# A change to a kernel

A Trainium2 kernel in raw Bass. Each change is traced through the code before it is run; then its result is given, and at the end why.

## The inputs

From the reference program:

~~~python
kernel_name = 'mk_metaformer_d2_conv_nchw96_09e4d5'
~~~

The reference program's inputs, by name, type and shape:

~~~text
x: float32 [2, 96, 256, 256]
L0_conv_qkv_w: float32 [288, 96]
L0_conv_qkv_b: float32 [288]
L0_conv_proj_w: float32 [96, 96]
L0_conv_proj_b: float32 [96]
L0_conv_rel_height: float32 [23, 16]
L0_conv_rel_width: float32 [23, 16]
L0_ffn_W1: float32 [384, 96]
L0_ffn_b1: float32 [384]
L0_ffn_W2: float32 [96, 384]
L0_ffn_b2: float32 [96]
L1_conv_f_w: float32 [96, 96]
L1_conv_f_b: float32 [96]
L1_conv_v_w: float32 [96, 96]
L1_conv_v_b: float32 [96]
L1_conv_proj_w: float32 [96, 96]
L1_conv_proj_b: float32 [96]
L1_conv_sim_alpha: float32 [1]
L1_conv_sim_beta: float32 [1]
L1_ffn_W1: float32 [384, 96]
L1_ffn_b1: float32 [384]
L1_ffn_W2: float32 [96, 384]
L1_ffn_b2: float32 [96]
~~~

## The kernel

This version passes the check below. Parts that the changes do not touch are left out, as marked.

~~~python
from contextlib import ExitStack
import numpy as np
import concourse.bass as bass
from concourse import mybir
ALU = mybir.AluOpType
ACT = mybir.ActivationFunctionType
AX = mybir.AxisListType
F32 = mybir.dt.float32
I32 = mybir.dt.int32
F16 = mybir.dt.float16
F8 = mybir.dt.float8e5
BATCH, C, SIDE = 2, 96, 256
# ... lines 13 to 20 left out
STRIPS = QS_ // WS
# ... lines 22 to 28 left out
TILES = NW // 2
HID = 4 * C
NK = HID // 128
# ... lines 32 to 34 left out
PROW = C + 1
# ... lines 36 to 40 left out
        self.sem, self.count = sem, count
    def at(self, step, k):
        return step * self.count + (k + 1)
def build(nc, x, tok, consts, out):
    with ExitStack() as ctx:
        def sb(name, shape, dt=F32):
            return ctx.enter_context(nc.sbuf_tensor(name, shape, dt))
        def signal(name, count):
            return Signal(ctx.enter_context(nc.semaphore(name)), count)
        def semaphore(name):
            return ctx.enter_context(nc.semaphore(name))
        stream = sb("stream", [128, STRIPS * TILES, C])
# ... lines 53 to 81 left out
        x1 = sb("x1", [128, TILES, C])
# ... lines 83 to 92 left out
        mr = sb("mr", [128, TILES, 2])
# ... lines 94 to 143 left out
        xn2s = [xn2, shifted[:, :, :, :].rearrange("p b i k -> p (b i k)")[:, 0:TILES * PROW].rearrange(
            "p (t c) -> p t c", c=PROW)]
        x1s = [x1, probs[:, :, :, :].rearrange("p b i n -> p (b i n)")[:, 0:TILES * C].rearrange(
# ... lines 147 to 152 left out
        wq_m = stream[0:C, :, :].rearrange("p t c -> p (t c)")[:, 0:NQW * NH * 32]
# ... lines 154 to 170 left out
        squared = signal("squared", 4)
        var_ready = signal("var_ready", 4)
        newton_x = signal("newton_x", 11)
        rstd_spread = signal("rstd_spread", 4)
        normed = signal("normed", 4)
        k_ready = signal("k_ready", 4)
        k_stored = signal("k_stored", 4)
        k_loaded = semaphore("k_loaded")
        xt_ready = signal("xt_ready", 2)
        win_ready = signal("win_ready", 4)
        rest_ready = signal("rest_ready", 4)
        v_ready = signal("v_ready", 8)
        v_stored = signal("v_stored", 8)
        v_masked = signal("v_masked", 4)
        q_ready = signal("q_ready", 6)
        q_stored = signal("q_stored", 6)
        s_ready = signal("s_ready", TILES)
        max_ready = signal("max_ready", TILES)
        s_shifted = signal("s_shifted", TILES)
        flip_ready = signal("flip_ready", 2 * TILES)
        exp_ready = signal("exp_ready", 2 * TILES)
        pv_ready = signal("pv_ready", TILES)
        sums_ready = signal("sums_ready", 2)
        heads_ready = signal("heads_ready", 2)
        heads_flip = signal("heads_flip", 2)
        heads_t_ready = signal("heads_t_ready", 2)
        proj_ready = signal("proj_ready", 2)
        res_loaded = semaphore("res_loaded")
        stream_saved = signal("stream_saved", 2)
        ln1_bn = signal("ln1_bn", 2)
        newton_c = signal("newton_c", 11)
        xn2_ready = signal("xn2_ready", 1)
        pool_ready = signal("pool_ready", 1)
        pool_saved = signal("pool_saved", 1)
        fill = [flipped[:, e, :] for e in range(2)]
        x1_ready = signal("x1_ready", 2)
        ffn_bn = signal("ffn_bn", 4)
        newton_f = signal("newton_f", 11)
        z_ready = signal("z_ready", 2)
        zt_flip = signal("zt_flip", 2)
        zt_ready = signal("zt_ready", 2)
        h_ready = signal("h_ready", 2 * NK)
        h_evac = signal("h_evac", 2 * NK)
        h_biased = signal("h_biased", 2 * NK)
        h_quant = signal("h_quant", 2 * NK)
        y_ready = signal("y_ready", 2)
# ... lines 217 to 223 stand in the diff
        feat_ready = signal("feat_ready", 2)
        fsq_ready = signal("fsq_ready", 2)
        dots_ready = signal("dots_ready", 2)
        norm2_ready = signal("norm2_ready", 3)
        newton_n = signal("newton_n", 10)
        cos_ready = signal("cos_ready", 1)
        sig_ready = signal("sig_ready", 1)
        win_step = signal("win_step", 5)
        simw_ready = signal("simw_ready", 1)
        simw_saved = signal("simw_saved", 1)
        gather_ready = signal("gather_ready", 1)
        gather_added = signal("gather_added", 1)
        c_loaded = signal("c_loaded", 2)
        c_bn = signal("c_bn", 3)
        newton_z = signal("newton_z", 11)
        st_flip = signal("st_flip", 2)
        st_ready = signal("st_ready", 2)
        mix_ready = signal("mix_ready", 2)
        out_flip = signal("out_flip", 2)
        out_evac = signal("out_evac", 2)
        out_stored = semaphore("out_stored")
        centre_pe = signal("centre_pe", 3)
        centre_dve = signal("centre_dve", 7)
        newton_q = signal("newton_q", 10)
        agg_pe = signal("agg_pe", 2)
        agg_dve = signal("agg_dve", 4)
        phase_done = semaphore("phase_done")
        const_loaded = semaphore("const_loaded")
        layer1_loaded = semaphore("layer1_loaded")
        setup_dve = semaphore("setup_dve")
        gate = semaphore("gate")
        setup_cast = semaphore("setup_cast")
        wq_psum = semaphore("wq_psum")
        wq_stored = semaphore("wq_stored")
        ENGINES = 5
        def phase_end(eng, q, k):
            eng.drain().then_inc(phase_done, 1)
            eng.wait_ge(phase_done, q * (3 * ENGINES) + (k + 1) * ENGINES)
            eng.sem_inc(gate, 1)
        n_const = len(consts) - 4
        n_wq = NQW * NH * 32 // 512
        block = ctx.enter_context(nc.Block())
        @block.sync
        def _(sp):
            def load(dst, name, done=const_loaded):
# ... lines 269 to 298 left out
            sp.sem_inc(out_stored, 16)
            def load_x(n, q, s):
                sp.wait_ge(centred.sem, centred.at(n, 0))
                sp.sem_inc(gate, 1)
                sp.dma_start(x_flat[0:C, :], x[q, 0:C, bass.ds(s * (WS * PADW), STRIP)]
                             ).then_inc(x_loaded, 16)
                sp.dma_start(x_flat[C:PROW, :], x[q, C:PROW, bass.ds(s * (WS * PADW), STRIP)]
                             ).then_inc(x_loaded, 16)
            def load_keys(n):
                sp.wait_ge(k_stored.sem, k_stored.at(n, 4))
                sp.wait_ge(s_ready.sem, s_ready.at(n, 0))
                sp.sem_inc(gate, 1)
# ... lines 311 to 315 left out
            def load_residual(n, f, q, s):
                sp.wait_ge(x1_ready.sem, x1_ready.at(f, 0))
                sp.sem_inc(gate, 1)
                sp.wait_ge(s_ready.sem, s_ready.at(n, 2))
                sp.sem_inc(gate, 1)
                sp.dma_start(x_tok[:, :, :].rearrange("p t c -> p (t c)"), tok[q, s, :, :]
                             ).then_inc(res_loaded, 16)
            with sp.Fori(0, QUADS) as q:
                load_x(q * STRIPS, q, 0)
                with sp.Fori(0, STRIPS - 1) as s:
# ... lines 326 to 332 left out
                with sp.Fori(0, STRIPS) as s:
                    sp.wait_ge(out_evac.sem, out_evac.at(q * STRIPS + s, 2))
                    sp.sem_inc(gate, 1)
                    sp.dma_start(out[q, :, bass.ds(s * WS, WS), :], out_s).then_inc(out_stored, 16)
                sp.wait_ge(out_stored, (q + 1) * (16 * STRIPS) + 16)
                sp.sem_inc(gate, 1)
# ... lines 339 to 341 left out
        def _(pe):
            mm = nc.tensor.matmul
            def setup():
                for sig in (mean_ready, var_ready, rstd_spread, k_ready, v_ready, q_ready, s_ready,
                            flip_ready, pv_ready, heads_flip, proj_ready, pool_ready, zt_flip, h_ready,
                            y_ready, ft_flip, feat_ready, gather_ready, st_flip, mix_ready, out_flip,
                            centre_pe, agg_pe):
                    pe.sem_inc(sig.sem, 1)
# ... lines 350 to 393 left out
            def make_queries(n, i):
# ... lines 395 to 399 left out
                if g == 0:
                    pe.wait_ge(xt_ready.sem, xt_ready.at(n, p + 1))
# ... lines 402 to 413 left out
            def make_main(n, i, dst):
                pe.wait_ge(win_ready.sem, win_ready.at(n, i + 1))
# ... lines 416 to 419 left out
            def make_rest(n, i, dst):
                pe.wait_ge(rest_ready.sem, rest_ready.at(n, i + 1))
# ... lines 422 to 428 left out
            def attend(n, f, ahead, b1, b2):
                def scores(p):
# ... lines 431 to 436 left out
                    pe.sem_inc(gate, 1)
# ... lines 438 to 467 left out
                def weigh(p):
# ... lines 469 to 472 left out
                    if p % 2 == 0:
                        pe.wait_ge(v_stored.sem, v_stored.at(n, p + 2))
                        pe.wait_ge(v_masked.sem, v_masked.at(n, p // 2 + 1))
# ... lines 476 to 490 left out
                def flip_heads(b):
# ... lines 492 to 501 left out
                    pe.sem_inc(gate, 1)
# ... lines 503 to 587 left out
            def flip_z(f, u):
                pe.wait_ge(z_ready.sem, z_ready.at(f, u + 1))
                if u == 1:
                    pe.wait_ge(zt_ready.sem, zt_ready.at(f, 1))
                pe.sem_inc(gate, 1)
# ... lines 593 to 596 left out
            def hidden(f, layer, i):
# ... lines 598 to 604 left out
                pe.sem_inc(gate, 1)
                mm(hidden_bank[i % 2], w1q[layer][:, k * 128:(k + 1) * 128], z8t[:, u, :],
                   start=True, stop=True).then_inc(h_ready.sem, 1)
            def output(f, layer, u, dst):
# ... lines 609 to 612 left out
                pe.sem_inc(gate, 1)
# ... lines 614 to 619 left out
            def pool(n):
                pe.wait_ge(xn2_ready.sem, xn2_ready.at(n, 1))
# ... lines 622 to 639 left out
            def centres(q):
# ... lines 641 to 650 left out
                pe.sem_inc(gate, 1)
            def features(m, xn2_m):
                for u in range(2):
                    pe.wait_ge(bn_ready.sem, bn_ready.at(m, 1))
                    pe.wait_ge(ft_ready.sem, ft_ready.at(m, u))
                    for j in range(4):
                        last = nc.tensor.transpose(misc[0:PROW, j * 128:(j + 1) * 128],
                                                   xn2_m[:, 4 * u + j, :], ident[:, :])
                    last.then_inc(ft_flip.sem, 1)
                for u in range(2):
                    pe.wait_ge(ft_ready.sem, ft_ready.at(m, u + 1))
                    pe.wait_ge(fsq_ready.sem, fsq_ready.at(m, 0))
                    pe.wait_ge(dots_ready.sem, dots_ready.at(m, 0))
# ... lines 664 to 667 left out
            def gather(m, xn2_m):
                pe.wait_ge(simw_ready.sem, simw_ready.at(m, 1))
                pe.wait_ge(gather_added.sem, gather_added.at(m, 0))
                for t in range(TILES):
                    last = mm(pv[0:PROW, 0:EM], xn2_m[:, t, :], simw[:, t, 0:EM],
                              start=(t == 0), stop=(t == TILES - 1))
                last.then_inc(gather_ready.sem, 1)
            def mixing(q):
# ... lines 676 to 683 left out
                pe.sem_inc(gate, 1)
            def flip_sims(m, before, u):
                pe.wait_ge(c_loaded.sem, c_loaded.at(m, 2))
                if u == 0:
                    pe.wait_ge(out_evac.sem, out_evac.at(before, 0))
# ... lines 689 to 699 left out
            def flip_out(m, f):
                for u in range(2):
                    pe.wait_ge(x2_ready.sem, x2_ready.at(f, u + 1))
# ... lines 703 to 706 left out
            def step_b(m, p, after):
                if after:
                    features(m + 1, xn2s[1 - p])
                gather(m, xn2s[p])
            def step_c(m, f, before, after):
# ... lines 712 to 715 left out
                if before:
# ... lines 717 to 719 left out
                if after:
# ... lines 721 to 723 left out
            def cluster(m, f, before):
                for u in range(2):
                    flip_sims(m, before, u)
# ... lines 727 to 729 left out
            with pe.Fori(0, QUADS) as q:
# ... lines 731 to 749 left out
                features(first, xn2s[0])
                step_b(first, 0, True)
                with pe.Fori(0, STRIPS // 2 - 1) as s:
                    m = q * STRIPS + 2 * s
                    step_b(m + 1, 1, True)
                    step_b(m + 2, 0, True)
                step_b(first + (STRIPS - 1), 1, False)
# ... lines 757 to 763 left out
                with pe.Fori(0, STRIPS // 2 - 2) as s:
# ... lines 765 to 772 left out
        def _(act):
            run = nc.scalar.activation
            def setup():
                for sig in (squared, k_stored, v_stored, q_stored, exp_ready, heads_t_ready, zt_ready,
                            h_evac, h_quant, y_evac, ft_ready, fsq_ready, sig_ready, st_ready, out_evac):
                    act.sem_inc(sig.sem, 1)
# ... lines 779 to 800 left out
            def store_rest(n, i, src):
                act.wait_ge(v_ready.sem, v_ready.at(n, 2 * i + 2))
                act.wait_ge(v_masked.sem, v_masked.at(n, max(i - 1, 0)))
# ... lines 804 to 876 left out
            def store_z(f, u):
                act.wait_ge(zt_flip.sem, zt_flip.at(f, u + 1))
                act.sem_inc(gate, 1)
# ... lines 880 to 884 left out
            def quantise(f, i):
                act.wait_ge(h_biased.sem, h_biased.at(f, i + 1))
                act.wait_ge(y_ready.sem, y_ready.at(f, 0))
                act.sem_inc(gate, 1)
                run(h8[:, i % NK, i // NK, :], h16[:, i % 4, :], ACT.Copy, saturate=False
                    ).then_inc(h_quant.sem, 1)
            def output(f, u, src):
                act.wait_ge(y_ready.sem, y_ready.at(f, u + 1))
                act.wait_ge(x2_ready.sem, x2_ready.at(f, 0))
# ... lines 894 to 927 left out
            def step_b(m, after):
                if after:
                    flip_features(m + 1)
                similarity(m)
                if after:
                    square_features(m + 1)
            def step_c(m, f, before, after):
# ... lines 935 to 941 left out
                if before:
# ... lines 943 to 945 left out
                if after:
# ... lines 947 to 960 left out
            with act.Fori(0, QUADS) as q:
# ... lines 962 to 970 left out
                with act.Fori(1, STRIPS - 1) as s:
# ... lines 972 to 976 left out
                step_b(first, True)
                with act.Fori(0, STRIPS // 2 - 1) as s:
                    m = q * STRIPS + 2 * s
                    step_b(m + 1, True)
                    step_b(m + 2, True)
                step_b(first + (STRIPS - 1), False)
                phase_end(act, q, 1)
                f0 = q * (2 * STRIPS) + STRIPS
                for k in range(2):
                    for u in range(2):
                        mix(first + k, u)
                step_c(first, f0, False, True)
                with act.Fori(0, STRIPS // 2 - 2) as s:
                    m, f = q * STRIPS + 2 * s, q * (2 * STRIPS) + (2 * s + STRIPS)
                    step_c(m + 1, f + 1, True, True)
                    step_c(m + 2, f + 2, True, True)
                for k in (STRIPS - 3, STRIPS - 2, STRIPS - 1):
                    step_c(first + k, f0 + k, True, k == STRIPS - 3)
                finish(first + (STRIPS - 1))
                phase_end(act, q, 2)
        @block.vector
        def _(dve):
            V = nc.vector
            def rsqrt_seed(newton, parts, cols, at=0):
                v, y = (t[0:parts, at:at + cols] for t in (rs_v, rs_y))
                V.tensor_scalar(y.bitcast(I32), v.bitcast(I32), -0.5, MAGIC, ALU.mult, ALU.add
                                ).then_inc(newton.sem, 1)
            def newton_step(step, parts, cols, newton, k, at=0, final=None):
                v, a, b, y = (t[0:parts, at:at + cols] for t in (rs_v, rs_a, rs_b, rs_y))
                dve.wait_ge(newton.sem, newton.at(step, k))
                V.scalar_tensor_tensor(a, y, -0.5, y, ALU.mult, ALU.mult).then_inc(newton.sem, 1)
                dve.wait_ge(newton.sem, newton.at(step, k + 1))
                V.tensor_tensor(b, a, v, ALU.mult).then_inc(newton.sem, 1)
                dve.wait_ge(newton.sem, newton.at(step, k + 2))
                V.scalar_tensor_tensor(y if final is None else final, b, 1.5, y, ALU.add, ALU.mult
                                       ).then_inc(newton.sem, 1)
            def rsqrt(step, parts, cols, newton, base, final=None):
                rsqrt_seed(newton, parts, cols)
                for i in range(3):
                    newton_step(step, parts, cols, newton, base + 1 + 3 * i,
                                final=final if i == 2 else None)
            def cast_weights(layer):
                last = V.tensor_copy(w1q[layer][:, :], w1f[:, :], saturate=False)
                last = V.tensor_copy(w2q[layer][:, :, :], w2f[:, :, :], saturate=False)
                last = V.tensor_copy(b1e[:, :], b1f[:, :], saturate=False)
                V.tensor_copy(b2e[:, :], b2f[:, :], saturate=False).then_inc(setup_cast, 1)
                dve.wait_ge(setup_cast, 2 * layer + 1)
                V.tensor_copy(b1q[layer][:, :], b1e[:, :])
                V.tensor_copy(b2q[layer][:, :], b2e[:, :]).then_inc(setup_cast, 1)
                dve.wait_ge(setup_cast, 2 * layer + 2)
# ... lines 1027 to 1033 stand in the diff
                V.memset(flipped[:, :, :], 0.0)
                V.memset(heads_t[:, :], 1.0)
                V.memset(vmain[:, :, :, :], 1.0)
                V.memset(xn2[:, :, :], 1.0)
                V.memset(simw[:, :, :], 1.0)
                V.memset(pool_w[:, :], 1.0 / (QS_ // 2) ** 2)
                dve.wait_ge(const_loaded, 16 * n_const)
                V.tensor_copy(ident8[:, :], ident[:, :], saturate=False)
                V.tensor_copy(vrest[:, :, :, DH], vmask[:, None, :].to_broadcast([C, NW, NH]))
                cast_weights(0)
                dve.wait_ge(layer1_loaded, 64)
                cast_weights(1)
                V.tensor_copy(wfa[:, 0:C], wft[:, :]).then_inc(setup_dve, 1)
            def centre_x(n, c):
                if c == 0:
                    dve.wait_ge(q_ready.sem, q_ready.at(n, 0))
                    dve.wait_ge(win_ready.sem, win_ready.at(n, 0))
                    dve.wait_ge(xt_ready.sem, xt_ready.at(n, 0))
                dve.wait_ge(mean_ready.sem, mean_ready.at(n, c + 1))
                V.tensor_tensor(xn_flat[0:PROW, c * CH:(c + 1) * CH],
                                x_flat[0:PROW, c * CH:(c + 1) * CH], work[c % 2][0:PROW, 0:CH],
                                ALU.subtract).then_inc(centred.sem, 1)
            def variance(n):
                dve.wait_ge(var_ready.sem, var_ready.at(n, 4))
                V.tensor_scalar(rs_v[0:VT, 0:16], misc[0:VT, 0:16], 1e-6, None, ALU.add
                                ).then_inc(newton_x.sem, 1)
            def normalise_x(n, c):
                dve.wait_ge(rstd_spread.sem, rstd_spread.at(n, c + 1))
                V.tensor_tensor(xn_flat[0:C, c * CH:(c + 1) * CH],
                                xn_flat[0:C, c * CH:(c + 1) * CH],
                                work[spread_bank[c]][0:C, 0:CH], ALU.mult).then_inc(normed.sem, 1)
            def attend(n, f, ahead, b1, slot):
                def normalise(b):
                    dve.wait_ge(pv_ready.sem, pv_ready.at(n, 4 * b + 4))
                    groups = pv[:, 0:4 * NH * VC].rearrange("p (a d) -> p a d", d=VC)
                    V.reciprocal(sums_inv[:, :], groups[:, :, DH]).then_inc(sums_ready.sem, 1)
                    dve.wait_ge(sums_ready.sem, sums_ready.at(n, b + 1))
                    dve.wait_ge(heads_flip.sem, heads_flip.at(n, b))
                    V.tensor_tensor(heads_out[:, :, :, :].rearrange("p t i d -> p (t i) d"),
                                    groups[:, :, 0:DH],
                                    sums_inv[:, :, None].to_broadcast([128, 4 * NH, DH]), ALU.mult
                                    ).then_inc(heads_ready.sem, 1)
                def residual(b):
                    dve.wait_ge(proj_ready.sem, proj_ready.at(n, b + 1))
                    dve.wait_ge(res_loaded, n * 16 + 16)
                    V.tensor_tensor(x1[:, 4 * b:4 * b + 4, :], x_tok[:, 4 * b:4 * b + 4, :],
                                    misc[:, 0:4 * C].rearrange("p (t c) -> p t c", c=C), ALU.add
                                    ).then_inc(x1_ready.sem, 1)
                for p in range(TILES):
# ... lines 1083 to 1088 left out
                    V.tensor_tensor(shifted_r[:, p % 2, :, :].rearrange("p (e g) k -> p e g k", e=2),
                                    sc[:, :, :, MAIN:NKEY],
                                    maxes[:, p % 2, :, :, None].to_broadcast([128, 2, NG, REST]),
                                    ALU.subtract)
                    V.tensor_tensor(shifted[:, p % 2, :, :].rearrange("p (e g) k -> p e g k", e=2),
                                    sc[:, :, :, 0:MAIN],
                                    maxes[:, p % 2, :, :, None].to_broadcast([128, 2, NG, MAIN]),
                                    ALU.subtract).then_inc(s_shifted.sem, 1)
# ... lines 1097 to 1114 left out
                    if p == 6:
# ... lines 1116 to 1118 left out
                        if b1:
                            dve.wait_ge(stream_saved.sem, stream_saved.at(n - 1, 0))
# ... lines 1121 to 1136 left out
            def ffn_stats(n, f, u):
                dve.wait_ge(x1_ready.sem, x1_ready.at(f, u + 1))
                for t in range(4 * u, 4 * u + 4):
                    last = V.bn_stats(bn6[:, t, :], x1[:, t, :])
                last.then_inc(ffn_bn.sem, 1)
                dve.wait_ge(ffn_bn.sem, ffn_bn.at(n, 2 * u + 1))
                dve.sem_inc(gate, 1)
# ... lines 1144 to 1146 left out
            def ffn_normalise(n, f):
                dve.wait_ge(ffn_bn.sem, ffn_bn.at(n, 4))
                V.tensor_scalar(rs_v[:, 0:TILES], mv[:, :, 1], 1e-5, None, ALU.add
                                ).then_inc(newton_f.sem, 1)
                dve.wait_ge(newton_f.sem, newton_f.at(n, 1))
                rsqrt(n, 128, TILES, newton_f, 1)
                dve.wait_ge(newton_f.sem, newton_f.at(n, 11))
                dve.wait_ge(zt_flip.sem, zt_flip.at(f, 0))
                dve.sem_inc(gate, 1)
                for t in range(TILES):
                    last = V.tensor_scalar(z8[:, t, :], x1[:, t, :], mv[:, t, 0:1], rs_y[:, t:t + 1],
                                           ALU.subtract, ALU.mult, saturate=False)
                    if t % 4 == 3:
                        last.then_inc(z_ready.sem, 1)
            def hidden(f, layer, i):
                dve.wait_ge(h_evac.sem, h_evac.at(f, i + 1))
                V.tensor_scalar(h16[:, i % 4, :], h16[:, i % 4, :],
                                b1q[layer][:, i % NK:i % NK + 1], 0.0, ALU.add, ALU.max
                                ).then_inc(h_biased.sem, 1)
            def output(f, layer, u, x1=x1):
                dve.wait_ge(y_evac.sem, y_evac.at(f, u + 1))
                V.tensor_tensor(y16[:, u, :, :], y16[:, u, :, :],
                                b2q[layer][:, None, :].to_broadcast([128, 4, C]), ALU.add
                                ).then_inc(y_biased.sem, 1)
                dve.wait_ge(y_biased.sem, y_biased.at(f, u + 1))
                V.tensor_tensor(x2[:, 4 * u:4 * u + 4, :], x1[:, 4 * u:4 * u + 4, :],
                                y16[:, u, :, :], ALU.add).then_inc(x2_ready.sem, 1)
            def next_stats(n, f):
                dve.wait_ge(x2_ready.sem, x2_ready.at(f, 2))
# ... lines 1176 to 1178 left out
            def pool_stats(n):
                dve.wait_ge(ln1_bn.sem, ln1_bn.at(n, 1))
                dve.sem_inc(gate, 1)
# ... lines 1182 to 1187 left out
                dve.wait_ge(newton_c.sem, newton_c.at(n, 1))
                dve.wait_ge(stream_saved.sem, stream_saved.at(n, 0))
                V.tensor_copy(mr[:, :, 0], mv_c[:, :, 0])
                rsqrt(n, 128, TILES, newton_c, 1, final=mr[:, :, 1])
            def pool_save(n, s):
                dve.wait_ge(pool_ready.sem, pool_ready.at(n, 1))
                V.tensor_copy(pool_parts[:, bass.ds(s, 1), :], misc[0:PROW, 0:2].rearrange(
                    "p (a b) -> p a b", a=1)).then_inc(pool_saved.sem, 1)
            def strip(n, f, ahead, b1, slot):
                attend(n, f, ahead, b1, slot)
                if not ahead:
                    for i in range(2 * NK):
                        hidden(f, 0, i)
                    dve.wait_ge(stream_saved.sem, stream_saved.at(n, 0))
                    for u in range(2):
                        output(f, 0, u)
                    next_stats(n, f)
                    pool_stats(n)
                    pool_save(n - 1, STRIPS - 2)
                    pool_save(n, STRIPS - 1)
            def centres(q):
                half = STRIPS // 2
                V.tensor_reduce(pooled[:, :, :],
                                pool_parts[:, :, :].rearrange("p (r s) c -> p r c s", s=half),
                                AX.X, ALU.add).then_inc(centre_dve.sem, 1)
                dve.wait_ge(centre_pe.sem, centre_pe.at(q, 1))
                V.tensor_copy(centre[:, :], misc[0:C, 0:M1]).then_inc(centre_dve.sem, 1)
                dve.wait_ge(centre_dve.sem, centre_dve.at(q, 2))
                V.tensor_tensor(centre_sq[:, :], centre[:, :], centre[:, :], ALU.mult
                                ).then_inc(centre_dve.sem, 1)
                dve.wait_ge(centre_pe.sem, centre_pe.at(q, 2))
                V.tensor_scalar(rs_v[0:C, 0:M1], misc[0:C, 8:8 + M1], 1e-24, None, ALU.max
                                ).then_inc(centre_dve.sem, 1)
                dve.wait_ge(centre_dve.sem, centre_dve.at(q, 4))
                rsqrt(q, C, M1, newton_q, 0)
                dve.wait_ge(newton_q.sem, newton_q.at(q, 10))
                V.tensor_tensor(centre_n[:, :], centre[:, :], rs_y[0:C, 0:M1], ALU.mult
                                ).then_inc(centre_dve.sem, 1)
                dve.wait_ge(centre_dve.sem, centre_dve.at(q, 5))
                V.tensor_tensor(centre_b[:, :, :], headmask[:, :, :],
                                centre_n[:, None, :].to_broadcast([C, E1, M1]), ALU.mult
                                ).then_inc(centre_dve.sem, 1)
                dve.wait_ge(centre_pe.sem, centre_pe.at(q, 3))
                V.tensor_copy(gathered[:, :, :], pooled[:, :, :].rearrange("p (o a) b -> p o (a b)", o=1)
                              .to_broadcast([PROW, E1, M1]))
                V.memset(xn2s[1][:, :, C:PROW], 1.0)
# ... lines 1234 to 1245 stand in the diff
                    dve.wait_ge(fsq_ready.sem, fsq_ready.at(m, u + 1))
                    V.tensor_copy(dots[:, 16 * u:16 * u + 16, :].rearrange("p (t e) m -> p t (e m)", e=E1),
                                  work[u][:, 0:4 * (C + EM)].rearrange("p (t c) -> p t c", c=C + EM)
                                  [:, :, C:C + EM]).then_inc(dots_ready.sem, 1)
                    V.tensor_reduce(rs_b[:, 16 * u:16 * u + 16],
                                    feat_sq[:, 4 * u:4 * u + 4, :].rearrange(
                                        "p t (e d) -> p (t e) d", d=DC),
                                    AX.X, ALU.add).then_inc(norm2_ready.sem, 1)
            def win(m):
                dve.wait_ge(norm2_ready.sem, norm2_ready.at(m, 2))
                V.tensor_scalar(rs_v[:, :], rs_b[:, :], 1e-24, None, ALU.max
                                ).then_inc(norm2_ready.sem, 1)
                dve.wait_ge(norm2_ready.sem, norm2_ready.at(m, 3))
                rsqrt(m, 128, TILES * E1, newton_n, 0)
                dve.wait_ge(newton_n.sem, newton_n.at(m, 10))
                V.tensor_tensor(cosines[:, :, :], dots[:, :, :],
                                rs_y[:, :, None].to_broadcast([128, TILES * E1, M1]), ALU.mult
                                ).then_inc(cos_ready.sem, 1)
                def best_of():
                    return best[:, :, None].to_broadcast([128, TILES * E1, M1])
                dve.wait_ge(sig_ready.sem, sig_ready.at(m, 1))
                V.tensor_reduce(best[:, :], sims[:, :, :], AX.X, ALU.max).then_inc(win_step.sem, 1)
                dve.wait_ge(win_step.sem, win_step.at(m, 1))
                V.tensor_tensor(winners[:, :, :], sims[:, :, :], best_of(), ALU.is_equal
                                ).then_inc(win_step.sem, 1)
                dve.wait_ge(win_step.sem, win_step.at(m, 2))
                V.tensor_tensor(ranks[:, :, :], winners[:, :, :], order[:, :, :], ALU.mult
                                ).then_inc(win_step.sem, 1)
                dve.wait_ge(win_step.sem, win_step.at(m, 3))
                V.tensor_reduce(best[:, :], ranks[:, :, :], AX.X, ALU.max).then_inc(win_step.sem, 1)
                dve.wait_ge(win_step.sem, win_step.at(m, 4))
                V.tensor_tensor(winners[:, :, :], ranks[:, :, :], best_of(), ALU.is_equal
                                ).then_inc(win_step.sem, 1)
                dve.wait_ge(win_step.sem, win_step.at(m, 5))
                dve.wait_ge(simw_saved.sem, simw_saved.at(m, 0))
                dve.wait_ge(gather_ready.sem, gather_ready.at(m, 0))
                V.tensor_tensor(simw[:, :, 0:EM], winners[:, :, :].rearrange("p (t e) m -> p t (e m)", e=E1),
                                sims[:, :, :].rearrange("p (t e) m -> p t (e m)", e=E1), ALU.mult
                                ).then_inc(simw_ready.sem, 1)
            def add_gathered(m):
                dve.wait_ge(gather_ready.sem, gather_ready.at(m, 1))
                dve.wait_ge(gather_added.sem, gather_added.at(m, 0))
                flat = gathered[:, :, :].rearrange("p e m -> p (e m)")
                V.tensor_tensor(flat, flat, pv[0:PROW, 0:EM], ALU.add).then_inc(gather_added.sem, 1)
            def mixing(q):
                dve.wait_ge(agg_pe.sem, agg_pe.at(q, 1))
                V.reciprocal(agg_r[:, :], misc[0:C, 32:32 + EM]).then_inc(agg_dve.sem, 1)
                dve.wait_ge(agg_dve.sem, agg_dve.at(q, 1))
                V.tensor_tensor(agg_a[:, :], agg_r[:, :], misc[0:C, 0:EM], ALU.mult
                                ).then_inc(agg_dve.sem, 1)
                dve.wait_ge(agg_dve.sem, agg_dve.at(q, 2))
                V.tensor_tensor(agg[:, :, :], agg_a[:, :].rearrange("p (e m) -> p e m", e=E1),
                                headmask[:, :, :], ALU.mult).then_inc(agg_dve.sem, 1)
                dve.wait_ge(agg_pe.sem, agg_pe.at(q, 2))
                V.tensor_copy(mix_w[0:EM, :], misc[0:EM, 64:64 + C]).then_inc(agg_dve.sem, 1)
            def mix(m, f, u, x1_m):
                dve.wait_ge(mix_ready.sem, mix_ready.at(m, u + 1))
                V.tensor_tensor(x1_m[:, 4 * u:4 * u + 4, :], xn2[:, 4 * u:4 * u + 4, 0:C],
                                work[u][:, 0:4 * C].rearrange("p (t c) -> p t c", c=C), ALU.add
                                ).then_inc(x1_ready.sem, 1)
            def stats_c(m, f, u, x1_m):
                dve.wait_ge(x1_ready.sem, x1_ready.at(f, u + 1))
                for t in range(4 * u, 4 * u + 4):
                    last = V.bn_stats(bn6[:, t, :], x1_m[:, t, :])
                last.then_inc(c_bn.sem, 1)
            def moments_c(m):
                dve.wait_ge(c_bn.sem, c_bn.at(m, 2))
                dve.sem_inc(gate, 1)
                for t in range(TILES):
                    last = V.bn_aggr(mv[:, t, :], bn6[:, t, :])
                last.then_inc(c_bn.sem, 1)
            def rsqrt_c(m):
                dve.wait_ge(c_bn.sem, c_bn.at(m, 3))
                V.tensor_scalar(rs_v[:, 0:TILES], mv[:, :, 1], 1e-5, None, ALU.add
                                ).then_inc(newton_z.sem, 1)
                dve.wait_ge(newton_z.sem, newton_z.at(m, 1))
                rsqrt(m, 128, TILES, newton_z, 1)
            def normalise_c(m, f, x1_m):
                dve.wait_ge(newton_z.sem, newton_z.at(m, 11))
                dve.wait_ge(zt_flip.sem, zt_flip.at(f, 0))
                dve.sem_inc(gate, 1)
                for t in range(TILES):
                    last = V.tensor_scalar(z8[:, t, :], x1_m[:, t, :], mv[:, t, 0:1], rs_y[:, t:t + 1],
# ... lines 1329 to 1340 stand in the diff
                    dve.wait_ge(x2_ready.sem, x2_ready.at(f, 0))
                    for u in range(2):
                        mix(m + 1, f + 1, u, x1s[1 - p])
                        stats_c(m + 1, f + 1, u, x1s[1 - p])
                    moments_c(m + 1)
                for i in range(NK):
                    hidden(f, 1, i)
                if after:
                    rsqrt_c(m + 1)
                for i in range(NK, 2 * NK):
                    hidden(f, 1, i)
                if after:
                    normalise_c(m + 1, f + 1, x1s[1 - p])
                dve.wait_ge(out_flip.sem, out_flip.at(m, 0))
                output(f, 1, 0, x1s[p])
                output(f, 1, 1, x1s[p])
            setup()
            with dve.Fori(0, QUADS) as q:
                first = q * STRIPS
                for c in range(4):
                    centre_x(first, c)
                variance(first)
                dve.wait_ge(newton_x.sem, newton_x.at(first, 1))
                rsqrt(first, VT, 16, newton_x, 1)
                for c in range(4):
                    normalise_x(first, c)
                strip(first, q * (2 * STRIPS), True, False, None)
                strip(first + 1, q * (2 * STRIPS) + 1, True, True, None)
                with dve.Fori(0, STRIPS - 3) as s:
                    strip(q * STRIPS + (s + 2), q * (2 * STRIPS) + (s + 2), True, True, s)
# ... lines 1371 to 1383 stand in the diff
                f0 = q * (2 * STRIPS) + STRIPS
                for u in range(2):
                    mix(first, f0, u, x1s[0])
                for u in range(2):
                    stats_c(first, f0, u, x1s[0])
                moments_c(first)
                rsqrt_c(first)
                normalise_c(first, f0, x1s[0])
                step_c(first, f0, 0, True)
                with dve.Fori(0, STRIPS // 2 - 1) as s:
                    m, f = q * STRIPS + 2 * s, q * (2 * STRIPS) + (2 * s + STRIPS)
                    step_c(m + 1, f + 1, 1, True)
                    step_c(m + 2, f + 2, 0, True)
                step_c(first + (STRIPS - 1), f0 + (STRIPS - 1), 1, False)
                phase_end(dve, q, 2)
        @block.gpsimd
# ... lines 1400 to 1406 stand in the diff
                pool.wait_ge(normed.sem, normed.at(n, 4))
                pool.sem_inc(gate, 1)
                for r in range(2):
                    P.tensor_copy(xt[0:PROW, r, :, :, :],
                                  xn[0:PROW, HALO:HALO + WS, HALO:HALO + QS_].rearrange(
                                      "p y (w r x) -> p r x w y", r=2, x=WS)[:, r]
                                  ).then_inc(xt_ready.sem, 1)
                pool.wait_ge(v_ready.sem, v_ready.at(n, 0))
                pool.sem_inc(gate, 1)
                for i in range(4):
                    for j in range(4):
                        w = 4 * i + j
                        last = P.tensor_copy(win_xn[:, w, :].rearrange("p (a b) -> p a b", b=KW),
                                             xn[0:PROW, :, WS * w:WS * w + KW])
                    last.then_inc(win_ready.sem, 1)
                    if i < 2:
                        repeat_rest(n, i)
            def repeat_rest(n, i):
                pool.wait_ge(win_ready.sem, win_ready.at(n, i + 1))
                if i >= 2:
                    pool.wait_ge(v_ready.sem, v_ready.at(n, 2 * i - 2))
                pool.sem_inc(gate, 1)
                P.tensor_copy(win_rest[:, i % 2, :, :].rearrange("p w (i k) -> p w i k", i=NH),
                              win_xn[:, 4 * i:4 * i + 4, None, MAIN:NKEY].to_broadcast(
                                  [PROW, 4, NH, REST])).then_inc(rest_ready.sem, 1)
            def mask_values(n, i):
                pool.wait_ge(v_stored.sem, v_stored.at(n, 2 * i + 2))
                pool.sem_inc(gate, 1)
# ... lines 1435 to 1447 stand in the diff
                P.tensor_copy(sim_all[:, bass.ds(s * TILES, TILES), :], simw[:, :, :]
                              ).then_inc(simw_saved.sem, 1)
            def save_stream(n, f, s):
                pool.wait_ge(x2_ready.sem, x2_ready.at(f, 2))
                pool.sem_inc(gate, 1)
                P.tensor_copy(stream[:, bass.ds(s * TILES, TILES), :], x2[:, :, :]
                              ).then_inc(stream_saved.sem, 1)
            def normalise_stream(n, s):
                pool.wait_ge(newton_c.sem, newton_c.at(n, 11))
                pool.sem_inc(gate, 1)
                pool.wait_ge(pool_ready.sem, pool_ready.at(n, 0))
                pool.sem_inc(gate, 1)
                for t in range(TILES):
                    last = P.tensor_scalar(xn2[:, t, 0:C], x2[:, t, :], mr[:, t, 0:1], mr[:, t, 1:2],
                                           ALU.subtract, ALU.mult)
                last.then_inc(xn2_ready.sem, 1)
                P.tensor_copy(stats_all[:, bass.ds(s * TILES, TILES), :], mr[:, :, :]
                              ).then_inc(stream_saved.sem, 1)
            def strip(n, f, s, ahead, b1, b2):
                mask_values(n, 0)
                repeat_rest(n, 2)
                if b2:
                    normalise_stream(n - 2, s - 2)
                mask_values(n, 1)
                repeat_rest(n, 3)
                mask_values(n, 2)
                mask_values(n, 3)
                if b1:
                    save_stream(n - 1, f - 1, s - 1)
                if ahead:
                    gather(n + 1)
            setup()
            with pool.Fori(0, QUADS) as q:
                first = q * STRIPS
                gather(first)
                strip(first, q * (2 * STRIPS), 0, True, False, False)
                strip(first + 1, q * (2 * STRIPS) + 1, 1, True, True, False)
                with pool.Fori(2, STRIPS - 1) as s:
                    strip(q * STRIPS + s, q * (2 * STRIPS) + s, s, True, True, True)
                n, f = q * STRIPS + (STRIPS - 1), q * (2 * STRIPS) + (STRIPS - 1)
                strip(n, f, STRIPS - 1, False, True, True)
                normalise_stream(n - 1, STRIPS - 2)
# ... lines 1490 to 1500 stand in the diff
                with pool.Fori(0, STRIPS) as s:
                    m, f = q * STRIPS + s, q * (2 * STRIPS) + (s + STRIPS)
                    pool.wait_ge(x1_ready.sem, x1_ready.at(f, 0))
                    pool.sem_inc(gate, 1)
                    pool.wait_ge(st_flip.sem, st_flip.at(m, 0))
                    pool.sem_inc(gate, 1)
                    P.tensor_copy(xn2[:, :, 0:C], stream[:, bass.ds(s * TILES, TILES), :]
                                  ).then_inc(c_loaded.sem, 1)
                    P.tensor_copy(simw[:, :, :], sim_all[:, bass.ds(s * TILES, TILES), :]
                                  ).then_inc(c_loaded.sem, 1)
                phase_end(pool, q, 2)
def lay_out(a):
    f = np.float32
    x = a["x"]
    big = np.zeros((BATCH, PROW, SIDE + 2 * HALO, SIDE + 2 * HALO), f)
    big[:, :C, HALO:-HALO, HALO:-HALO] = x
    big[:, C, HALO:-HALO, HALO:-HALO] = 1.0
    xq = np.empty((QUADS, PROW, PADW, PADW), f)
    for q in range(QUADS):
        b, r, c = q // 4, (q // 2) % 2, q % 2
        xq[q] = big[b, :, r * QS_:r * QS_ + PADW, c * QS_:c * QS_ + PADW]
    w, bias = a["L0_conv_qkv_w"], a["L0_conv_qkv_b"]
    k = {}
    k["wqx"] = np.concatenate([w[:C], bias[:C, None]], 1)
    m = np.zeros((C, NQW, NH, 32), f)
    rw, rh = a["L0_conv_rel_width"], a["L0_conv_rel_height"]
    wk = np.zeros((PROW, C), f)
    wv = np.zeros((PROW, C), f)
    wp = np.zeros((PROW, C), f)
    wp[C] = a["L0_conv_proj_b"]
    for h in range(NH):
        rows = slice(h * DH, (h + 1) * DH)
        at = ((h % 2) * NG + h // 2) * DH
        for par in range(2):
            for xx in range(WS):
                m[rows, par * WS + xx, h, 0:DH] = np.eye(DH, dtype=f)
                for j in range(KW):
                    m[rows, par * WS + xx, h, DH + (j + WS * par) % 16] = rw[KW - 1 + j - xx]
        for y in range(WS):
            for i in range(KW):
                m[rows, 2 * WS + y, h, i] = rh[KW - 1 + i - y]
        wk[:C, at:at + DH] = w[C + h * DH:C + (h + 1) * DH].T
        wk[C, at:at + DH] = bias[C + h * DH:C + (h + 1) * DH]
        wv[:C, at:at + DH] = w[2 * C + h * DH:2 * C + (h + 1) * DH].T
        wv[C, at:at + DH] = bias[2 * C + h * DH:2 * C + (h + 1) * DH]
# ... lines 1546 to 1601 left out
~~~

## The check

Each version is built for the chip and then run in the instruction-level simulator with its race detector on. The run must end, and the outputs must be finite and agree with the reference within bounds. A version can fail by a data race, a semaphore race, a deadlock, NaN or inf, wrong values, a read of memory that it has not written, or a refusal by the build. The simulator fills memory that was never written with NaN and refuses most reads of bytes that still belong to an earlier tile.

## Change 1, to the kernel above

~~~diff
--- before.py
+++ after.py
@@ -217,7 +217,7 @@
         y_evac = signal("y_evac", 2)
         y_biased = signal("y_biased", 2)
         x2_ready = signal("x2_ready", 2)
-        b_loaded = signal("b_loaded", 2)
+        b_loaded = signal("b_loaded", 1)
         bn_ready = signal("bn_ready", 1)
         ft_flip = signal("ft_flip", 2)
         ft_ready = signal("ft_ready", 2)
@@ -1027,7 +1027,7 @@
             def setup():
                 for sig in (centred, newton_x, normed, max_ready, s_shifted, x1_ready,
                             sums_ready, heads_ready, ln1_bn, newton_c, pool_saved, ffn_bn,
-                            newton_f, z_ready, h_biased, c_bn, newton_z, y_biased, x2_ready, bn_ready, dots_ready,
+                            newton_f, z_ready, h_biased, c_bn, newton_z, y_biased, x2_ready, dots_ready,
                             norm2_ready, newton_n, cos_ready, win_step, simw_ready, gather_added,
                             centre_dve, newton_q, agg_dve):
                     dve.sem_inc(sig.sem, 1)
@@ -1234,12 +1234,6 @@
                 V.tensor_copy(wfa[:, C:C + EM], misc[0:PROW, 16:16 + EM]).then_inc(centre_dve.sem, 1)
                 dve.wait_ge(centre_dve.sem, centre_dve.at(q, 7))
                 dve.sem_inc(gate, 1)
-            def normalise_b(m, xn2_m):
-                dve.wait_ge(b_loaded.sem, b_loaded.at(m, 2))
-                for t in range(TILES):
-                    last = V.tensor_scalar(xn2_m[:, t, 0:C], x1[:, t, :], mr[:, t, 0:1], mr[:, t, 1:2],
-                                           ALU.subtract, ALU.mult)
-                last.then_inc(bn_ready.sem, 1)
             def compare(m):
                 for u in range(2):
                     dve.wait_ge(feat_ready.sem, feat_ready.at(m, u + 1))
@@ -1329,12 +1323,10 @@
                                            ALU.subtract, ALU.mult, saturate=False)
                     if t % 4 == 3:
                         last.then_inc(z_ready.sem, 1)
-            def step_b(m, p, before, after):
+            def step_b(m, before):
                 compare(m)
                 if before:
                     add_gathered(m - 1)
-                if after:
-                    normalise_b(m + 1, xn2s[1 - p])
                 win(m)
             def step_c(m, f, p, after):
                 if after:
@@ -1371,13 +1363,9 @@
                 strip(first + (STRIPS - 1), q * (2 * STRIPS) + (STRIPS - 1), False, True, STRIPS - 3)
                 phase_end(dve, q, 0)
                 centres(q)
-                normalise_b(first, xn2s[0])
-                step_b(first, 0, False, True)
-                with dve.Fori(0, STRIPS // 2 - 1) as s:
-                    m = q * STRIPS + 2 * s
-                    step_b(m + 1, 1, True, True)
-                    step_b(m + 2, 0, True, True)
-                step_b(first + (STRIPS - 1), 1, True, False)
+                step_b(first, False)
+                with dve.Fori(1, STRIPS) as s:
+                    step_b(q * STRIPS + s, True)
                 add_gathered(first + (STRIPS - 1))
                 phase_end(dve, q, 1)
                 mixing(q)
@@ -1400,7 +1388,7 @@
         def _(pool):
             P = nc.gpsimd
             def setup():
-                for sig in (win_ready, rest_ready, xt_ready, v_masked, xn2_ready, stream_saved, b_loaded, simw_saved, c_loaded):
+                for sig in (win_ready, rest_ready, xt_ready, v_masked, xn2_ready, stream_saved, b_loaded, bn_ready, simw_saved, c_loaded):
                     pool.sem_inc(sig.sem, 1)
                 pool.wait_ge(setup_dve, 1)
             def gather(n):
@@ -1435,13 +1423,20 @@
                 P.tensor_tensor(vrest[:, 4 * i:4 * i + 4, :, 0:DH], vstage[:, i % 2, :, :, :],
                                 vmask[:, None, :, None].to_broadcast([C, 4, NH, DH]), ALU.mult
                                 ).then_inc(v_masked.sem, 1)
-            def load_b(m, s):
-                pool.wait_ge(bn_ready.sem, bn_ready.at(m, 0))
-                pool.sem_inc(gate, 1)
-                P.tensor_copy(x1[:, :, :], stream[:, bass.ds(s * TILES, TILES), :]
-                              ).then_inc(b_loaded.sem, 1)
+            def normalise_b(m, s, xn2_m, reused):
+                if reused:
+                    pool.wait_ge(gather_ready.sem, gather_ready.at(m - 2, 1))
+                    pool.sem_inc(gate, 1)
                 P.tensor_copy(mr[:, :, :], stats_all[:, bass.ds(s * TILES, TILES), :]
                               ).then_inc(b_loaded.sem, 1)
+                pool.wait_ge(b_loaded.sem, b_loaded.at(m, 1))
+                pool.sem_inc(gate, 1)
+                for t in range(TILES):
+                    last = P.tensor_scalar(
+                        xn2_m[:, t, 0:C],
+                        stream[:, bass.ds(s * TILES + t, 1), :].rearrange("p o c -> p (o c)"),
+                        mr[:, t, 0:1], mr[:, t, 1:2], ALU.subtract, ALU.mult)
+                last.then_inc(bn_ready.sem, 1)
             def save_sims(m, s):
                 pool.wait_ge(simw_ready.sem, simw_ready.at(m, 1))
                 pool.sem_inc(gate, 1)
@@ -1490,11 +1485,12 @@
                 save_stream(n, f, STRIPS - 1)
                 normalise_stream(n, STRIPS - 1)
                 phase_end(pool, q, 0)
-                load_b(q * STRIPS, 0)
-                load_b(q * STRIPS + 1, 1)
-                with pool.Fori(0, STRIPS - 2) as s:
-                    load_b(q * STRIPS + (s + 2), s + 2)
-                    save_sims(q * STRIPS + s, s)
+                normalise_b(q * STRIPS, 0, xn2s[0], False)
+                normalise_b(q * STRIPS + 1, 1, xn2s[1], False)
+                with pool.Fori(0, STRIPS // 2 - 1) as h:
+                    for p in range(2):
+                        save_sims(q * STRIPS + (2 * h + p), 2 * h + p)
+                        normalise_b(q * STRIPS + (2 * h + p + 2), 2 * h + p + 2, xn2s[p], True)
                 save_sims(q * STRIPS + (STRIPS - 2), STRIPS - 2)
                 save_sims(q * STRIPS + (STRIPS - 1), STRIPS - 1)
                 phase_end(pool, q, 1)
~~~

### Trace

1. Hunks, in order.
   - `b_loaded` goes from count 2 to count 1.
   - DVE `setup` drops the initial increment of `bn_ready`; Pool `setup` gains it.
   - DVE `normalise_b` is removed (it read `x1` and `mr`, wrote `xn2_m`, waited on `b_loaded`).
   - DVE `step_b` loses `p` and `after`. Its loop becomes one call, then `Fori(1, STRIPS)`.
   - Pool `load_b` (into `x1` and `mr`) becomes Pool `normalise_b`, which copies `stats_all` to `mr` and reads `stream` directly into `xn2s[p]`.
   - The Pool phase-B loop becomes two prologue calls plus `Fori(0, STRIPS // 2 - 1)` with two inner trips.

2. Counts. `at(step, k)` is `step * count + (k + 1)`, and each semaphore starts at 1 from `setup`. For `b_loaded` with count 1, after the copy of m the value is 1 + (m + 1) = m + 2, and `b_loaded.at(m, 1)` is m + 2. `bn_ready` behaves the same way: PE's `bn_ready.at(m, 1)` needs m + 2, reached by the increment of strip m. The initial increment of `bn_ready` exists exactly once, now in Pool's list.

3. Trips. Pool calls `normalise_b` for s = 0 and 1, then for h = 0 on s = 2 and 3, up to h = STRIPS/2 - 2 on STRIPS - 2 and STRIPS - 1. That is STRIPS calls. `save_sims` runs 0 and 1 at h = 0, up to STRIPS - 3, and the two tail calls finish it. Buffer parity: s = 2h + p + 2 has parity p and uses `xn2s[p]`. PE uses `features(first, xn2s[0])`, `step_b(m + 1, 1, True)` and `step_b(m + 2, 0, True)`, which agrees. DVE runs `compare` and `win` for 0 through STRIPS - 1, with `add_gathered(m - 1)` from 1 and the last one after the loop: STRIPS additions, as before.

4. Can Pool overwrite `xn2s[p]` while PE still reads it? Strip m reuses the buffer of m - 2. Pool waits `gather_ready.at(m - 2, 1)`, value m. The initial 1 plus gathers 0 through m - 2 makes m, so the gather of m - 2 has finished. The transposes in `features(m - 2, ...)` come earlier on PE, and the Trainium skill's tensor engine page has matmuls start and complete in program order. The `gather_ready` wait closes the overwrite.

5. `mr` on Pool. The copy is read as a pointer scalar after `pool.wait_ge(b_loaded.sem, b_loaded.at(m, 1))`, so the read after write has its wait. Does the copy for first + 1 overwrite `mr` while the scalars of `first` still read it? No semaphore stands between them. Both instructions cover the same partitions, and the Trainium skill's GPSIMD page says core k starts N + 1 only when its share of N is finished, each core keeping its own 16 partitions. Each core therefore finishes its reads before rewriting its own rows. No DVE instruction reads `mr` in phase B now.

6. `stream` and `stats_all` were written by Pool in phase A. `phase_end(pool, q, 0)` drains and waits for all five engines, which orders them before phase B. `x1` loses its phase-B writer and reader together; phase C writes it with `mix` before `stats_c` reads it.

7. Does removing the DVE work break an order PE relied on? Formerly `bn_ready` of `first` came from DVE after `centres`. Now Pool may raise it while DVE is still in `centres`. `features` transposes into `misc`, whose columns `misc[0:PROW, 16:16 + EM]` DVE still copies into `wfa` with increment 7 of `centre_dve`; PE also needs the column of ones from `V.memset(xn2s[1][:, :, C:PROW], 1.0)`. PE's own `centres(q)` has its body left out except for a trailing `pe.sem_inc(gate, 1)`. Everywhere printed such a gate follows a wait, and a wait at the end of `centres` fits increment 7. The exact line is not visible, so no fault can be rested on it. If that wait is there, the memset is covered too, being ahead of the `wfa` copy on a strict FIFO queue.

8. DVE's memset and Pool's scalars on `xn2s[1]` can run at the same time. The memset touches element 96 of each 97-element row, and Pool writes `xn2_m[:, t, 0:C]`, elements 0 to 95. The bytes are disjoint. All phase-A users of `shifted` are behind the phase barrier. Whether any temporary of `centres` shares those bytes lies in omitted lines.

9. Deadlock? PE's order is features(0), features(1), gather(0), features(2), gather(1). features(2) needs Pool's strip 2, which needs `save_sims(0)` and gather(0). gather(0) needs `win(0)`, which needs ACT's `similarity(0)`, and ACT reaches that after flipping features(1), whose input is already in the prologue. `win(1)` needs `simw_saved.at(1, 0)`, the save of 0, issued before `normalise_b(2)`. For a middle m, features(m + 1) needs gather(m - 1), already earlier on PE. The last trip has `after` False and needs no further strip. Every dependency points backward.

10. Removed DVE waits: only `b_loaded.at(m, 2)`. It guarded `x1` and `mr`, which DVE no longer reads here. `add_gathered` and `win` keep `gather_ready`, `gather_added`, `norm2_ready` and `simw_saved`.

11. Legality. `P.tensor_scalar` with two `[P, 1]` scalars from `mr` already appears in `normalise_stream`. The operands are in SBUF, and `stream` is fp32 by the default of `sb`. The slice `bass.ds(s * TILES + t, 1)` reaches (STRIPS - 1) * TILES + 7, the last row of `STRIPS * TILES`. Merging a dimension of one with `c` leaves C contiguous elements on 128 partitions. No tensor is added, so space is unchanged.

12. Weighing: counts, parity, reuse and progress all close. The riskiest new access is Pool's early write of `xn2s[p]`; for reuse `pool.wait_ge(gather_ready.sem, gather_ready.at(m - 2, 1))` closes it. What remains open is PE's hidden final wait in `centres`, whose absence would give a race on `misc`; the trailing gate argues against that. The forecast is a pass.

Verdict before the run: it passes the check (chance of passing: 83 in 100).

### Result

The version failed with a data race.

~~~text
RaceCondition: Single-core race (core 0)
WRITE(mr) without proper synchronization with prior op READ(mr) which is Pool instruction #596, but this WRITE is only synchronized with Pool instructions through #595.
Prior Instruction I-21562 :  PL TensorScalarPtr out=[dt.float32@xn2_set:[[776, 128], [1, 96]]] in=[dt.float32@stream_set:[[12288, 128], [1, 96]], dt.float32@mr_set:[[16, 128], [1, 1]], dt.float32@mr_set+1:[[16, 128], [1, 1]]] op0=AluOpType.subtract reverse0=False op1=AluOpType.mult reverse1=False apply_transpose=False is_tensor_scalar_addr=False is_scalar_tensor_tensor=False is_tensor_tensor_scan=False negate_second_output=False 
Current Instruction I-21570 :  PL TensorCopy out=[dt.float32@mr_set:[[16, 128], [1, 16]]] in=[dt.float32@stats_all_set+16:[[256, 128], [1, 16]]]  update:S[b_loaded]++1
  Fi
~~~

## Why change 1 failed

Another version passed the same check. Against the failing version:

~~~diff
--- before.py
+++ after.py
@@ -1427,15 +1427,16 @@
                 if reused:
                     pool.wait_ge(gather_ready.sem, gather_ready.at(m - 2, 1))
                     pool.sem_inc(gate, 1)
+                pool.wait_ge(bn_ready.sem, bn_ready.at(m, 0))
+                pool.sem_inc(gate, 1)
+                P.tensor_copy(x1[:, :, :], stream[:, bass.ds(s * TILES, TILES), :])
                 P.tensor_copy(mr[:, :, :], stats_all[:, bass.ds(s * TILES, TILES), :]
                               ).then_inc(b_loaded.sem, 1)
                 pool.wait_ge(b_loaded.sem, b_loaded.at(m, 1))
                 pool.sem_inc(gate, 1)
                 for t in range(TILES):
-                    last = P.tensor_scalar(
-                        xn2_m[:, t, 0:C],
-                        stream[:, bass.ds(s * TILES + t, 1), :].rearrange("p o c -> p (o c)"),
-                        mr[:, t, 0:1], mr[:, t, 1:2], ALU.subtract, ALU.mult)
+                    last = P.tensor_scalar(xn2_m[:, t, 0:C], x1[:, t, :], mr[:, t, 0:1], mr[:, t, 1:2],
+                                           ALU.subtract, ALU.mult)
                 last.then_inc(bn_ready.sem, 1)
             def save_sims(m, s):
                 pool.wait_ge(simw_ready.sem, simw_ready.at(m, 1))
~~~

The message names two Pool instructions. The first is the t = 0 `tensor_scalar` of strip 0, which reads `mr` at offsets 0 and 1. The second is the next strip's `P.tensor_copy(mr[:, :, :], stats_all[...])`; its source `stats_all_set+16` is s = 1, since TILES * 2 = 16.

Between them, `normalise_b(q * STRIPS + 1, 1, xn2s[1], False)` waits for nothing. Pool's last wait was on `b_loaded`, satisfied by strip 0's `mr` copy, likely #595. The rule behind the message: a later write on the same engine needs a wait or an explicit drain that covers the earlier read.

In the `reused` trips, `gather_ready.at(m - 2, 1)` covers it. On PE, `features(m - 1)` comes before `gather(m - 2)` and waits `bn_ready.at(m - 1, 1)`. The second prologue call alone is bare.

The repair's `pool.wait_ge(bn_ready.sem, bn_ready.at(m, 0))`, value m + 1, waits until strip m - 1's last `tensor_scalar` is done. It orders the pair properly. The `x1` staging is not needed for this pair.

On a chip this pair does no harm. Both instructions show 128 partitions with no start offset, so each core rewrites only its own rows after finishing its share of the reads, as the Trainium skill's GPSIMD page states. Only the checker objects; a chip was not run.

The trace in hindsight. Step 5 went wrong. It found the exact pair and wrote "No semaphore stands between them", then closed it with core order: "Each core therefore finishes its reads before rewriting its own rows." That holds for the chip, but it assumed the race detector accepts Pool program order as ordering. The printed code argued against this: the same function puts `pool.wait_ge(b_loaded.sem, b_loaded.at(m, 1))` between two neighbouring Pool instructions, and the check includes a race detector.

Step 10 is right that `b_loaded.at(m, 2)` is the only removed DVE wait, but it looked at DVE alone. No step lists the Pool wait that the diff also deletes, `pool.wait_ge(bn_ready.sem, bn_ready.at(m, 0))` in `load_b`. In the passing kernel that line kept Pool's `mr` copy behind DVE's reads, and its need survived the move to Pool.

Step 12 then said that reuse closes, which is false for `mr` under this check, and ranked the `xn2s[p]` write as riskiest, although it had a wait and the `mr` copy in the second prologue call had none. The counts in steps 2 to 4 are right.

To carry over. When a consumer moves onto the engine that refills its operand, keep the reuse wait and check each prologue call for it: this check's race detector demands a wait or an explicit drain for a Pool write after a Pool read, even where each core stays on its own partitions.
